# A change to a kernel

A Trainium2 kernel in raw Bass. Each change is traced through the code before it is run; then its result is given, and at the end why.

## The inputs

The reference program's inputs, by name, type and shape:

~~~text
x: float32 [512, 1024]
src: int32 [8192]
dst: int32 [8192]
L0_gnn_W_hh: float32 [2048, 1024]
L0_gnn_b_hh: float32 [1024]
L0_gnn_W_oo: float32 [2048, 1024]
L0_gnn_b_oo: float32 [1024]
L0_gnn_W_ho: float32 [2048, 1024]
L0_gnn_b_ho: float32 [1024]
L0_gnn_W_a: float32 [1024, 1]
L0_gnn_b_a: float32 [1]
L0_gnn_W_hn: float32 [2048, 1024]
L0_gnn_b_hn: float32 [1024]
L0_gnn_W_on: float32 [2048, 1024]
L0_gnn_b_on: float32 [1024]
L1_gnn_W: float32 [1024, 1024]
L1_gnn_b: float32 [1024]
~~~

## The kernel

This version passes the check below. Parts that the changes do not touch are left out, as marked.

~~~python
from contextlib import ExitStack
import concourse.bass as bass
from concourse import mybir
P = 128
FB = 512
KB = 1024
ALU = mybir.AluOpType
ACT = mybir.ActivationFunctionType
AX = mybir.AxisListType
# ... lines 10 to 15 stand in the diff
NH = 128
EPS = 1e-5
BIG = 1e30
def gnn_kernel(nc, x, src, dst, W_hh, b_hh, W_oo, b_oo, W_ho, b_ho, W_a, b_a,
               W_hn, b_hn, W_on, b_on, W1, b1, out):
    N, D = x.shape
    E = src.shape[0]
    NM = N // P
    KT = D // P
    NN = D // FB
    ET = E // P
    T_HH, T_OO = E_HH // P, E_OO // P
    T_HO = ET - T_HH - T_OO
    EARLY = T_HH + T_OO
    assert NM == 4 and KT == 8 and NN == 2 and N == FB and NH == P
    with ExitStack() as ctx:
        def sem(name):
            return ctx.enter_context(nc.semaphore(name))
# ... lines 34 to 36 left out
        def sb(name, shape, dt, size=None, over=None, shift=0):
            width = mybir.dt.size(dt)
            for n in shape[1:]:
                width *= n
            if over is None:
                off = at.get("end", BASE)
                at["end"] = off + -(-(size or width) // 32) * 32
            else:
                off = at[over] + shift
            at[name] = off
            return nc.alloc_sbuf_tensor_at(name, shape, dt, offset=off)
        actT_h = sb("actT_h", [P, KT, N], F32R)
        actT_l = sb("actT_l", [P, KT, N], F32R)
        hrow = sb("hrow", [P, NM, D], F32)
        ring_h = sb("ring_h", [P, KT, FB], F32R)
# ... lines 52 to 79 stand in the diff
        rstd = sb("rstd", [P, NM], F32)
        mx3 = sb("mx3", [P, 3, NM], F32)
# ... lines 82 to 85 left out
        rowid = sb("rowid", [P, NM], F32)
        ones = sb("ones", [P, 1], F32)
        var_e = sb("var_e", [P, NM], F32)
        rs_in = sb("rs_in", [P, NM], F32)
        rs_root = sb("rs_root", [P, NM], F32)
        rs_t = sb("rs_t", [P, NM], F32)
# ... lines 92 to 102 stand in the diff
        adj_h = sb("adj_h", [P, NM, N], F32R, over="logit_d")
        adj_l = sb("adj_l", [P, NM, N], F32R, over="count_d")
# ... lines 105 to 120 stand in the diff
        s_slot = sem("w_slots_free")
        s_afree = sem("a_banks_free")
# ... lines 123 to 129 stand in the diff
        s_rsin = sem("rsqrt_input")
        s_root = sem("square_roots")
        s_h = sem("h_rows")
        s_norm = sem("h_normed")
        s_tp = sem("transposed_banks")
# ... lines 135 to 142 stand in the diff
        s_oh = sem("onehots_ready")
        s_ohu = sem("onehot_slots_free")
        s_kind = sem("kind_counted")
        s_kfree = sem("kind_banks_free")
# ... lines 147 to 160 left out
        s_out = sem("out_rows")
        s_outst = [sem(f"out_stored{i}") for i in range(2 * NM)]
        def passes(hi, lo, mh, ml):
# ... lines 164 to 177 stand in the diff
            for t, (w, _) in enumerate(KINDS):
                with sp.Fori(0, 2) as half:
                    for n in range(NN):
                        for k in range(KT):
                            load(w, half * D, n, (half * NN + n) + t * 2 * NN, k)
            q = CH_EDGE
            for w, row, n, _ in NODE[0] + NODE[1]:
# ... lines 185 to 196 stand in the diff
                    sp.wait_ge(s_out, i + 1)
                    sp.dma_start(out[m * P:(m + 1) * P, n * FB:(n + 1) * FB], topsum[:, m, n * FB:(n + 1) * FB]).then_inc(s_outst[i], 16)
            for i in range(2 * NM):
                sp.wait_ge(s_outst[i], 16)
        @block.gpsimd
# ... lines 202 to 245 stand in the diff
            pool.wait_ge(s_hr_l, NM)
            for m in range(NM):
                pool.dma_start(hrow[:, m, :], x[m * P:(m + 1) * P, :]).then_inc(s_xr[m], 16)
        UPD = [(0, 0), (0, 1), (1, 0), (2, 0), (3, 0), (1, 1), (2, 1), (3, 1)]
        UPD_CHUNK = [0, 1, 2, 2, 2, 3, 3, 3]
        def chunk_done(eng, q):
# ... lines 252 to 268 stand in the diff
                nc.scalar.activation(hrow[:, m, :], hrow[:, m, :], ACT.Relu).then_inc(s_h, 1)
            def high(dst, b, count):
                act.wait_ge(s_tp, count)
                nc.scalar.copy(dst, ps[:, b, :]).then_inc(s_th, 1)
            for k in range(KT):
                high(actT_h[:, k, :], k, k + 1)
            def round_w(q, k):
                act.wait_ge(s_raw[k % RAW], (q * 2 + k // RAW) * 16 + 16)
                act.wait_ge(s_slot, q * KT + k + 1)
                nc.scalar.copy(ring_h[:, k, :], raw[:, k % RAW, :]).then_inc(s_high, 1)
            def copy_a(t, n, m):
                b = n * NM + m
                chunk_done(act, t * 4 + n)
                if b >= 2:
                    act.wait_ge(s_ast[m % 2], t * 64 + (b // 2) * 16)
                nc.scalar.copy(stage[:, m % 2, :], ps[:, b, :]).then_inc(s_afree, 1)
                act.wait_ge(s_afree, t * 8 + b + 1)
                act.dma_start(tab_a[bass.ds(t * N + m * P, P), n * FB:(n + 1) * FB], stage[:, m % 2, :]).then_inc(s_ast[m % 2], 16)
            def store_b(t, n, m):
                b = n * NM + m
                if b < 2:
                    act.wait_ge(s_ast[m % 2], t * 64 + 64)
                act.wait_ge(s_bfree, t * 8 + 8 + b + 1)
                act.dma_start(tab_b[bass.ds(t * N + m * P, P), n * FB:(n + 1) * FB], stage[:, 2 + m % 2, :]).then_inc(s_bst[m % 2], 16)
            def chunk(q, n, also=None):
                for k in range(KT):
                    round_w(q, k)
                    if also and k % 2 == 1:
                        also(n, k // 2)
# ... lines 298 to 310 left out
            for c in range(4):
                chunk(q + c, c)
            q += 4
            act.wait_ge(s_edge, ET + GB)
            for m in range(NM):
                nc.scalar.copy(hrow_h[:, m, :], hrow[:, m, :]).then_inc(s_hr_h, 1)
            act.wait_ge(s_mx, 1)
            for t in range(3):
# ... lines 319 to 334 stand in the diff
            for i, (m, n) in enumerate(UPD):
# ... lines 336 to 375 stand in the diff
                return mm
            def chunk(q, n, ms, bank_free=None):
                for k in range(KT):
                    pe.wait_ge(s_low, RAW + q * KT + k + 1)
                    for m in ms:
                        if k == 0 and bank_free:
                            bank_free(n, m)
                        for i, (w, v) in enumerate(passes(actT_h[:, k, m * P:(m + 1) * P], actT_l[:, k, m * P:(m + 1) * P],
                                                          ring_h[:, k, :], ring_l[:, k, :])):
                            mm = nc.tensor.matmul(ps[:, n * NM + m, :], w, v, start=(k == 0 and i == 0),
                                                  stop=(k == KT - 1 and i == 2))
                    mm.then_inc(s_slot, 1)
            with pe.Fori(0, 3) as t:
                for n in range(NN):
                    chunk(t * 4 + n, n, range(NM), lambda n, m: pe.wait_ge(s_bfree, t * 8 + n * NM + m + 1))
                for n in range(NN):
# ... lines 392 to 420 stand in the diff
                chunk(q + c, n, ms)
            q += 4
            pe.wait_ge(s_top, 8)
            pe.wait_ge(s_att, 1)
            for k in range(NM):
                for m in range(NM):
                    mm = nc.tensor.transpose(ps[:, k, m * P:(m + 1) * P], logit_d[:, 0, m, k * P:(k + 1) * P], ident[:, :])
                mm.then_inc(s_tp, 1)
            pe.wait_ge(s_adj, 1)
            for m in range(NM):
# ... lines 431 to 437 stand in the diff
                    pe.wait_ge(s_dinv, 1)
                    for m in range(NM):
                        for k in range(NM):
                            mm = nc.tensor.matmul(ps[:, 5, m:m + 1], adj[:, k, m * P:(m + 1) * P], dinv[:, k:k + 1], start=(k == 0), stop=(k == NM - 1))
                    mm.then_inc(s_deg, 1)
                if f == 5:
                    pe.wait_ge(s_dinv, 2)
# ... lines 445 to 464 stand in the diff
            dve.sem_inc(s_bfree, 8)
            dve.sem_inc(s_edge, GB)
            chain = [0]
            def step(ins):
                chain[0] += 1
# ... lines 470 to 482 stand in the diff
                roots[0] += 1
                nc.vector.tensor_copy(rs_in[:, :], val).then_inc(s_rsin, 1)
                dve.wait_ge(s_rsin, roots[0])
                dve.wait_ge(s_root, roots[0])
                step(nc.vector.reciprocal(out, rs_root[:, :]))
                step(nc.vector.tensor_tensor(rs_t[:, :], out, out, ALU.mult))
                step(nc.vector.tensor_tensor(rs_t[:, :], rs_t[:, :], rs_in[:, :], ALU.mult))
                step(nc.vector.tensor_scalar(rs_t[:, :], rs_t[:, :], -0.5, 1.5, ALU.mult, ALU.add))
                return nc.vector.tensor_tensor(out, out, rs_t[:, :], ALU.mult)
            def row_stats(m, row):
                for i in range(2):
                    ins = nc.vector.bn_stats(stats[:, m, i, :], row[:, i * FB:(i + 1) * FB])
                step(ins)
                step(nc.vector.bn_aggr(mv[:, m, :], stats[:, m, :, :].rearrange("p a b -> p (a b)")))
            def row_scales():
                step(nc.vector.tensor_scalar(var_e[:, :], mv[:, :, 1], EPS, None, ALU.add))
                step(rsqrt(rstd[:, :], var_e[:, :]))
            def norm(m, src_row, dst_row):
# ... lines 501 to 510 stand in the diff
            for k in range(KT):
                low(actT_l[:, k, :], actT_h[:, k, :], k, k + 1)
            def low_w(q, k):
                dve.wait_ge(s_high, q * KT + k + 1)
                nc.vector.tensor_tensor(ring_l[:, k, :], raw[:, k % RAW, :], f32(ring_h[:, k, :]), ALU.subtract).then_inc(s_low, 1)
            def copy_b(t, n, m):
                b = n * NM + m
                chunk_done(dve, t * 4 + 2 + n)
# ... lines 519 to 533 stand in the diff
                    low_w(4 + n, k)
# ... lines 535 to 546 stand in the diff
                for m in range(NM):
# ... lines 548 to 597 stand in the diff
            q = CH_EDGE
            for c in range(1, 4):
                for k in range(KT):
                    low_w(q + c, k)
            q += 4
            step(nc.vector.tensor_tensor(adj[:, :, :], count_d[:, 0, :, :], count_d[:, 1, :, :], ALU.add))
            step(nc.vector.tensor_tensor(adj[:, :, :], adj[:, :, :], count_d[:, 2, :, :], ALU.add))
            for k in range(NM):
                ins = nc.vector.scalar_tensor_tensor(out=adj[:, k, :], in0=iota_f[:, :], scalar=rowid[:, k:k + 1],
                                                     in1=adj[:, k, :], op0=ALU.is_equal, op1=ALU.add)
            ins.then_inc(s_adj, 1)
            for t in range(3):
                dve.wait_ge(s_exp, NM * (t + 1))
                ins = nc.vector.tensor_tensor(logit_d[:, t, :, :], logit_d[:, t, :, :], count_d[:, t, :, :], ALU.mult)
# ... lines 612 to 617 left out
            for k in range(NM):
                ins = nc.vector.tensor_scalar(logit_d[:, 0, k, :], logit_d[:, 0, k, :], rden[:, k:k + 1], None, ALU.mult)
            ins.then_inc(s_att, 1)
            dve.wait_ge(s_hr_h, NM)
            for m in range(NM):
                nc.vector.tensor_tensor(hrow_l[:, m, :], hrow[:, m, :], f32(hrow_h[:, m, :]), ALU.subtract).then_inc(s_hr_l, 1)
            dve.wait_ge(s_bias2, 48)
            for i, (m, n) in enumerate(UPD):
# ... lines 626 to 635 stand in the diff
            nc.vector.tensor_tensor(adj_l[:, :, :], adj[:, :, :], f32(adj_h[:, :, :]), ALU.subtract).then_inc(s_adjs, 1)
            for k in range(KT):
# ... lines 638 to 648 stand in the diff
                nc.vector.tensor_tensor(topsum[:, m, c], topsum[:, m, c], ps[:, n * NM + m, :], ALU.add).then_inc(s_bsum, 1)
            q += 4
            for i, (m, n) in enumerate(UPD):
                dve.wait_ge(s_brelu, i + 1)
# ... lines 653 to 658 stand in the diff
                row_stats(m, hrow[:, m, :])
            row_scales()
            for m in range(NM):
                step(norm(m, hrow[:, m, :], topsum[:, m, :]))
                nc.vector.tensor_scalar(topsum[:, m, :], topsum[:, m, :], 0.0, dinv[:, m:m + 1], ALU.max, ALU.mult).then_inc(s_norm, 1)
            for m in range(NM):
# ... lines 665 to 683 stand in the diff
    import numpy as _np
# ... lines 685 to 697 left out
~~~

## The check

Each version is built for the chip and then run in the instruction-level simulator with its race detector on. The run must end, and the outputs must be finite and agree with the reference within bounds. A version can fail by a data race, a semaphore race, a deadlock, NaN or inf, wrong values, a read of memory that it has not written, or a refusal by the build. The simulator fills memory that was never written with NaN and refuses most reads of bytes that still belong to an earlier tile.

## Change 1, to the kernel above

~~~diff
--- before.py
+++ after.py
@@ -10,6 +10,8 @@
 F32 = mybir.dt.float32
 F32R = mybir.dt.float32r
 U16 = mybir.dt.uint16
+BF16 = mybir.dt.bfloat16
+FP16 = mybir.dt.float16
 I32 = mybir.dt.int32
 U32 = mybir.dt.uint32
 E_HH, E_OO = 256, 1280
@@ -52,28 +54,33 @@
         ring_l = sb("ring_l", [P, KT, FB], F32R)
         RAW = 4
         raw = sb("raw", [P, RAW, FB], F32)
-        GB = 4
-        gath_a = sb("gath_a", [P, GB, D], F32)
-        gath_b = sb("gath_b", [P, GB, D], F32)
+        GB = 8
+        gath = sb("gath", [P, GB, D], F32)
         logit_d = sb("logit_d", [P, 3, NM, N], F32)
         count_d = sb("count_d", [P, 3, NM, N], U16)
-        onehot = sb("onehot", [P, 2, 4, N], F32R)
+        topsum = sb("topsum", [P, NM, D], F32)
+        onehot = sb("onehot", [P, 2, 4, N], BF16, over="topsum", shift=2 * NM * D)
         stage = sb("stage", [P, 4, FB], F32)
         bias3 = sb("bias3", [P, 3, D], F32)
         wa_b = sb("wa_b", [P, D], F32)
-        iota_f = sb("iota_f", [P, N], F32)
+        iota_f = sb("iota_f", [P, N], FP16)
         ident = sb("ident", [P, P], F32)
-        zeros_r = sb("zeros_r", [P, N], F32R)
-        rows_i = sb("rows_i", [ET, 2, P], I32)
-        rows_f = sb("rows_f", [ET, 2, P], F32)
-        node_f = sb("node_f", [P, ET, 2], F32)
-        tabl_f = sb("tabl_f", [P, ET, 2], F32)
+        zeros_r = sb("zeros_r", [P, N], BF16)
+        rows_i = sb("rows_i", [ET, 2, P], I32, over="topsum")
+        rows_f = sb("rows_f", [ET, 3, P], F32, over="topsum", shift=8 * P)
+        span = sb("span", [ET, 2], F32)
+        span_b = sb("span_b", [ET, 2], F32)
+        base = sb("base", [ET, 1], F32)
+        span_i = sb("span_i", [1, 2, ET], I32)
+        node_f = sb("node_f", [P, ET, 3], F32)
+        tabl_f = sb("tabl_f", [P, ET, 2], F32, over="topsum", shift=20 * P)
         tabl_i = sb("tabl_i", [P, ET, 2], U32)
         tabl_s = sb("tabl_s", [P, GB, 2], U32)
         lg = sb("lg", [P, ET], F32)
         lgb = sb("lgb", [P, ET], F32)
-        lgh = sb("lgh", [P, ET], F32R)
-        lgl = sb("lgl", [P, ET], F32)
+        lgr = sb("lgr", [P, ET], F32)
+        lgp = sb("lgp", [P, 3, ET], BF16)
+        lgs = sb("lgs", [P, 3, ET], F32)
         ba = sb("ba", [P, 1], F32)
         stats = sb("stats", [P, NM, 2, 6], F32)
         mv = sb("mv", [P, NM, 2], F32)
@@ -92,11 +99,9 @@
         dinv = sb("dinv", [P, NM], F32)
         wrow = sb("wrow", [P, NM], F32)
         assert at["end"] <= nc.sbuf_usable_end, at["end"] - nc.sbuf_usable_end
-        w1row = sb("w1row", [P, KT, D], F32, over="gath_b")
-        w1t_s = sb("w1t_s", [P, 4, FB], F32, over="onehot")
-        hrow_h = sb("hrow_h", [P, NM, D], F32R, over="gath_a")
-        hrow_l = sb("hrow_l", [P, NM, D], F32R, over="gath_b")
-        topsum = sb("topsum", [P, NM, D], F32, over="onehot")
+        hrow_h = sb("hrow_h", [P, NM, D], F32R, over="gath")
+        hrow_l = sb("hrow_l", [P, NM, D], F32R, over="gath", shift=4 * NM * D)
+        w1row = sb("w1row", [P, 4, D], F32, over="logit_d", shift=4 * NM * N)
         attT_h = sb("attT_h", [P, NM, N], F32R, over="logit_d", shift=4 * NM * N)
         attT_l = sb("attT_l", [P, NM, N], F32R, over="logit_d", shift=8 * NM * N)
         adj = sb("adj", [P, NM, N], F32, over="stage")
@@ -105,16 +110,12 @@
         ps = ctx.enter_context(nc.psum_tensor("ps", [P, 8, FB], F32))
         tab_a = nc.dram_tensor("tab_a", [3 * N, D], F32).ap()
         tab_b = nc.dram_tensor("tab_b", [3 * N, D], F32).ap()
-        w1t = nc.dram_tensor("w1t", [D, D], F32).ap()
         s_x = [sem(f"x_loaded{m}") for m in range(NM)]
         s_idx = sem("edges_loaded")
         s_const = sem("consts_loaded")
         s_bias = sem("bias_loaded")
         s_bias2 = sem("bias2_loaded")
         s_w1row = sem("w1_loaded")
-        s_w1t = sem("w1t_banks")
-        s_w1e = sem("w1t_copied")
-        s_w1st = [sem(f"w1t_stored{i}") for i in range(4)]
         s_raw = [sem(f"raw_loaded{i}") for i in range(RAW)]
         s_high = sem("w_high_ready")
         s_low = sem("w_low_ready")
@@ -123,7 +124,6 @@
         s_bfree = sem("b_banks_free")
         s_ast = [sem(f"a_stored{i}") for i in range(2)]
         s_bst = [sem(f"b_stored{i}") for i in range(2)]
-        s_esum = sem("edge_sums")
         s_pool = sem("pool_chain")
         s_gconst = sem("consts_made")
         s_v = sem("vector_chain")
@@ -135,8 +135,12 @@
         s_th = sem("transposed_high")
         s_tl = sem("transposed_low")
         s_idxT = sem("edges_transposed")
+        s_spanok = sem("edge_blocks_ready")
         s_idxok = sem("edges_ready")
+        s_ga = [sem(f"gathered_src{i}") for i in range(GB)]
         s_g = [sem(f"gathered{i}") for i in range(GB)]
+        s_cdone = sem("counts_ready")
+        s_ccopy = sem("counts_copied")
         s_edge = sem("gather_slots_free")
         s_stg = sem("index_staged")
         s_seen = sem("index_seen")
@@ -164,14 +168,18 @@
             return ((hi, mh), (hi, ml), (lo, mh))
         block = ctx.enter_context(nc.Block())
         KINDS = ((W_ho, b_ho), (W_oo, b_oo), (W_hh, b_hh))
+        TILES = (T_HO, T_OO, T_HH)
         CH_EDGE = 3 * 2 * NN
         NODE = [[(w, r, n, ms) for w, ms in ((W_hn, (0,)), (W_on, (1, 2, 3))) for n in range(NN)] for r in (0, D)]
-        LAST = [(w1t, 0, n, (0, 1, 2, 3)) for n in range(NN)]
+        TP_H = KT
+        TP_ATT = TP_H + NM
+        TP_Z = TP_ATT + KT
+        TP_W1 = TP_Z + KT
+        TP_G = TP_W1 + KT
         @block.sync
         def _(sp):
             for m in range(NM):
-                sp.dma_start(gath_a[:, m, :], x[m * P:(m + 1) * P, :]).then_inc(s_x[m], 16)
-            sp.dma_start(w1row[:, :, :], W1.rearrange("(o p) i -> p o i", p=P)).then_inc(s_w1row, 16)
+                sp.dma_start(gath[:, m, :], x[m * P:(m + 1) * P, :]).then_inc(s_x[m], 16)
             def load(w, row, n, q, k):
                 sp.wait_ge(s_low, q * KT + k + 1)
                 sp.dma_start(raw[:, k % RAW, :], w[bass.ds(row + k * P, P), n * FB:(n + 1) * FB]).then_inc(s_raw[k % RAW], 16)
@@ -185,12 +193,9 @@
                 for k in range(KT):
                     load(w, row, n, q, k)
                 q += 1
-            for i in range(4):
-                sp.wait_ge(s_w1st[i], 16 * 4)
-            for w, row, n, _ in LAST:
-                for k in range(KT):
-                    load(w, row, n, q, k)
-                q += 1
+            for n in range(NN):
+                sp.wait_ge(s_tp, TP_Z if n == 0 else TP_W1)
+                sp.dma_start(w1row[:, :, :], W1[n * FB:(n + 1) * FB, :].rearrange("(o p) i -> p o i", p=P)).then_inc(s_w1row, 16)
             for n in range(NN):
                 for m in range(NM):
                     i = n * NM + m
@@ -202,44 +207,63 @@
         def _(pool):
             for j, e in enumerate((src, dst)):
                 rows = e.rearrange("(t p) -> t p", p=P)
-                pool.dma_start(rows_i[0:T_HO, j, :], rows[EARLY:ET, :]).then_inc(s_idx, 16)
-                pool.dma_start(rows_i[T_HO:ET, j, :], rows[0:EARLY, :]).then_inc(s_idx, 16)
+                to = 0
+                for first, n in ((EARLY, T_HO), (T_HH, T_OO), (0, T_HH)):
+                    pool.dma_start(rows_i[to:to + n, j, :], rows[first:first + n, :]).then_inc(s_idx, 16)
+                    to += n
+            nc.gpsimd.iota(iota_f[:, :], [[1, N]], base=0, channel_multiplier=0,
+                           allow_small_or_imprecise_dtypes=True).then_inc(s_gconst, 1)
+            nc.gpsimd.memset(zeros_r[:, :], 0.0).then_inc(s_gconst, 1)
+            nc.gpsimd.memset(ident[:, :], 0.0).then_inc(s_pool, 1)
+            pool.wait_ge(s_pool, 1)
+            nc.gpsimd.affine_select(out=ident[:, :], in_=ident[:, :], compare_op=ALU.not_equal, fill=1.0,
+                                    base=0, pattern=[[-1, P]], channel_multiplier=1).then_inc(s_gconst, 1)
+            nc.gpsimd.iota(rowid[:, :], [[P, NM]], base=0, channel_multiplier=1,
+                           allow_small_or_imprecise_dtypes=True).then_inc(s_gconst, 1)
+            nc.gpsimd.memset(ones[:, :], 1.0).then_inc(s_gconst, 1)
+            for m in range(NM):
+                pool.wait_ge(s_x[m], 16)
             pool.dma_start(wa_b[:, :], W_a.rearrange("d a -> a d").partition_broadcast(P)).then_inc(s_const, 16)
             pool.dma_start(ba[:, :], b_a.rearrange("(a d) -> a d", a=1).partition_broadcast(P)).then_inc(s_const, 16)
             for t, (_, b) in enumerate(KINDS):
                 pool.dma_start(bias3[:, t, :], b.rearrange("(a d) -> a d", a=1).partition_broadcast(P)).then_inc(s_bias, 16)
-            nc.gpsimd.memset(ident[:, :], 0.0).then_inc(s_pool, 1)
-            pool.wait_ge(s_pool, 1)
-            nc.gpsimd.affine_select(out=ident[:, :], in_=ident[:, :], compare_op=ALU.not_equal, fill=1.0,
-                                    base=0, pattern=[[-1, P]], channel_multiplier=1).then_inc(s_gconst, 1)
-            nc.gpsimd.iota(iota_f[:, :], [[1, N]], base=0, channel_multiplier=0,
-                           allow_small_or_imprecise_dtypes=True).then_inc(s_gconst, 1)
-            nc.gpsimd.iota(rowid[:, :], [[P, NM]], base=0, channel_multiplier=1,
-                           allow_small_or_imprecise_dtypes=True).then_inc(s_gconst, 1)
-            nc.gpsimd.memset(ones[:, :], 1.0).then_inc(s_gconst, 1)
-            nc.gpsimd.memset(zeros_r[:, :].bitcast(F32), 0.0).then_inc(s_gconst, 1)
             pool.wait_ge(s_idxok, 1)
-            def gather(q, s, rows):
+            def gather_src(q, s, kinds):
                 pool.wait_ge(s_edge, q + 1)
                 nc.gpsimd.tensor_copy(tabl_s[:, s, :], tabl_i[:, bass.ds(q, 1), :].rearrange("p a b -> p (a b)")).then_inc(s_stg, 1)
                 pool.wait_ge(s_stg, q + 1)
                 pool.sem_inc(s_seen, 1)
-                for j, (buf, tab) in enumerate(((gath_a, tab_a), (gath_b, tab_b))):
-                    pool.indirect_dma_start(out=buf[:, s, :], out_offset=None, in_=tab[0:rows, :],
-                                            in_offset=bass.IndirectOffsetOnAxis(ap=tabl_s[:, s, j:j + 1], axis=0)
-                                            ).then_inc(s_g[s], 16)
-            for i in range(2):
-                pool.wait_ge(s_ast[i], 16 * 4)
-                pool.wait_ge(s_bst[i], 16 * 4)
+                pool.indirect_dma_start(out=gath[:, s, :], out_offset=None, in_=tab_a[0:kinds * N, :],
+                                        in_offset=bass.IndirectOffsetOnAxis(ap=tabl_s[:, s, 0:1], axis=0)).then_inc(s_ga[s], 16)
+            def gather_dst(s, u, kinds):
+                pool.wait_ge(s_ga[s], u * 16 + 16)
+                pool.sem_inc(s_seen, 1)
+                pool.indirect_dma_start(out=gath[:, s, :], out_offset=None, in_=tab_b[0:kinds * N, :],
+                                        in_offset=bass.IndirectOffsetOnAxis(ap=tabl_s[:, s, 1:2], axis=0),
+                                        compute_op=ALU.add).then_inc(s_g[s], 16)
+            def gather_run(first, n, kinds, s0=0):
+                for i in range(n):
+                    gather_src(first + i, s0 + i, kinds)
+                    if i:
+                        gather_dst(s0 + i - 1, (first + i - 1) // GB, kinds)
+                gather_dst(s0 + n - 1, (first + n - 1) // GB, kinds)
+            def tables_landed(kinds):
+                for i in range(2):
+                    pool.wait_ge(s_ast[i], 64 * kinds)
+                    pool.wait_ge(s_bst[i], 64 * kinds)
+            tables_landed(1)
             with pool.Fori(0, T_HO // GB) as i:
                 for s in range(GB):
-                    gather(i * GB + s, s, N)
-            for i in range(2):
-                pool.wait_ge(s_ast[i], 16 * 12)
-                pool.wait_ge(s_bst[i], 16 * 12)
-            with pool.Fori(T_HO // GB, ET // GB) as i:
-                for s in range(GB):
-                    gather(i * GB + s, s, 3 * N)
+                    gather_src(i * GB + s, s, 1)
+                    if s:
+                        gather_dst(s - 1, i, 1)
+                gather_dst(GB - 1, i, 1)
+            gather_run(T_HO // GB * GB, T_HO % GB, 1)
+            tables_landed(2)
+            gather_run(T_HO, GB - T_HO % GB, 2, T_HO % GB)
+            gather_run(ET - GB, T_HO + T_OO - (ET - GB), 2)
+            tables_landed(3)
+            gather_run(T_HO + T_OO, T_HH, 3, (T_HO + T_OO) % GB)
             pool.wait_ge(s_bfree, 8 + 3 * 8)
             for t, b in enumerate((b_hn, b_on, b1)):
                 pool.dma_start(bias3[:, t, :], b.rearrange("(a d) -> a d", a=1).partition_broadcast(P)).then_inc(s_bias2, 16)
@@ -252,17 +276,12 @@
             eng.wait_ge(s_slot, KT + q * KT + KT)
         @block.scalar
         def _(act):
-            for b in range(NN * KT):
-                n, k = b // KT, b % KT
-                act.wait_ge(s_w1t, b + 1)
-                if b >= 4:
-                    act.wait_ge(s_w1st[b % 4], 16 * (b // 4))
-                nc.scalar.copy(w1t_s[:, b % 4, :], ps[:, b % 8, :]).then_inc(s_w1e, 1)
-                act.wait_ge(s_w1e, b + 1)
-                act.dma_start(w1t[k * P:(k + 1) * P, n * FB:(n + 1) * FB], w1t_s[:, b % 4, :]).then_inc(s_w1st[b % 4], 16)
             def root(i):
                 act.wait_ge(s_rsin, i + 1)
                 nc.scalar.activation(rs_root[:, :], rs_in[:, :], ACT.Sqrt).then_inc(s_root, 1)
+            for i in range(3):
+                act.wait_ge(s_cdone, i + 1)
+                nc.scalar.copy(count_d[:, i, :, :], ps[:, 0:NM, :]).then_inc(s_ccopy, 1)
             root(0)
             for m in range(NM):
                 act.wait_ge(s_norm, m + 1)
@@ -319,16 +338,13 @@
                 for k in range(NM):
                     nc.scalar.activation(logit_d[:, t, k, :], logit_d[:, t, k, :], ACT.Exp,
                                          bias=nmx[:, k:k + 1]).then_inc(s_exp, 1)
-            done = KT
             for k in range(NM):
-                high(attT_h[:, k, :], k, done + k + 1)
-            done += NM
+                high(attT_h[:, k, :], k, TP_H + k + 1)
             act.wait_ge(s_adj, 1)
             root(1)
             nc.scalar.copy(adj_h[:, :, :], adj[:, :, :]).then_inc(s_adjs, 1)
             for k in range(KT):
-                high(actT_h[:, k, :], k, done + k + 1)
-            done += KT
+                high(actT_h[:, k, :], k, TP_ATT + k + 1)
             for c in range(4):
                 chunk(q + c, c)
             q += 4
@@ -336,40 +352,74 @@
                 act.wait_ge(s_bsum, i + 1)
                 v = topsum[:, m, n * FB:(n + 1) * FB]
                 nc.scalar.activation(v, v, ACT.Relu).then_inc(s_brelu, 1)
+            def high_w1(q, k, b, count):
+                act.wait_ge(s_tp, count)
+                act.wait_ge(s_slot, q * KT + k + 1)
+                nc.scalar.copy(ring_h[:, k, :], ps[:, b, :]).then_inc(s_high, 1)
+            for k in range(KT):
+                high_w1(q, k, k, TP_Z + k + 1)
             root(2)
             for m in range(NM):
                 act.wait_ge(s_norm, NM + m + 1)
                 nc.scalar.copy(hrow_h[:, m, :], topsum[:, m, :]).then_inc(s_hr_h, 1)
-            for n in range(1):
-                chunk(q, 0)
-            for k in range(KT):
-                high(actT_h[:, k, :], k, done + k + 1)
-            chunk(q + 1, 1)
+            for k in range(KT):
+                high(actT_h[:, k, :], k, TP_W1 + k + 1)
+            for k in range(KT):
+                high_w1(q + 1, k, NM + k % NM, TP_G + k + 1)
         @block.tensor
         def _(pe):
             pe.sem_inc(s_slot, KT)
             pe.sem_inc(s_ohu, 2)
             pe.wait_ge(s_gconst, 5)
-            pe.wait_ge(s_w1row, 16)
-            for b in range(NN * KT):
-                n, k = b // KT, b % KT
-                if b >= 8:
-                    pe.wait_ge(s_w1e, b - 7)
-                for o in range(4):
-                    mm = nc.tensor.transpose(ps[:, b % 8, o * P:(o + 1) * P], w1row[:, n * 4 + o, k * P:(k + 1) * P], ident[:, :])
-                mm.then_inc(s_w1t, 1)
-            pe.wait_ge(s_w1e, NN * KT)
             pe.wait_ge(s_idxT, 1)
+            for j in range(3):
+                nc.tensor.transpose(ps[:, 7, j * ET:(j + 1) * ET], rows_f[:, j, :], ident[0:ET, 0:ET])
             for j in range(2):
-                mm = nc.tensor.transpose(ps[:, 7, j * ET:(j + 1) * ET], rows_f[:, j, :], ident[0:ET, 0:ET])
+                mm = nc.tensor.transpose(ps[0:1, 6, j * ET:(j + 1) * ET], span_b[:, j:j + 1], ident[0:ET, 0:ET])
             mm.then_inc(s_idxT, 1)
-            pe.wait_ge(s_idxok, 1)
+            pe.wait_ge(s_spanok, 1)
+            def accumulate(q, s, parts, stop=False):
+                pe.wait_ge(s_oh, oh_seen[0] + q + 1)
+                lo = pe.value_load(span_i[0:1, 0, bass.ds(q, 1)], min_val=0, max_val=NM - 1)
+                hi = pe.value_load(span_i[0:1, 1, bass.ds(q, 1)], min_val=0, max_val=NM - 1)
+                def block(j):
+                    for i in range(parts):
+                        mm = nc.tensor.matmul(ps[:, bass.ds(lo + j, 1), :].rearrange("p a n -> p (a n)"),
+                                              onehot[:, s, 1 + i, j * P:(j + 1) * P], onehot[:, s, 0, :],
+                                              start=False, stop=False, skip_group_check=True)
+                    return mm
+                with pe.If(hi > lo):
+                    for j in range(1, NM):
+                        block(j)
+                block(0).then_inc(s_ohu, 1)
+            oh_seen = [0]
+            def open_banks():
+                for b in range(7):
+                    nc.tensor.matmul(ps[:, b, :], zeros_r[:, 0:P], zeros_r[:, :], start=True, stop=False, skip_group_check=True)
+            def close_banks(done):
+                for b in range(7):
+                    mm = nc.tensor.matmul(ps[:, b, :], zeros_r[:, 0:P], zeros_r[:, :], start=False, stop=True, skip_group_check=True)
+                mm.then_inc(done, 1)
+            def all_tiles(parts, free, done):
+                q0 = 0
+                for kind, tiles in enumerate(TILES):
+                    if kind:
+                        pe.wait_ge(free, kind)
+                    open_banks()
+                    with pe.Fori(0, tiles // 2) as i:
+                        for s in range(2):
+                            accumulate(i * 2 + q0 + s, s, parts)
+                    close_banks(done)
+                    q0 += tiles
+            all_tiles(1, s_ccopy, s_cdone)
+            oh_seen[0] = ET
+            pe.wait_ge(s_ccopy, 3)
             pe.wait_ge(s_h, NM)
             for k in range(KT):
                 for m in range(NM):
                     mm = nc.tensor.transpose(ps[:, k, m * P:(m + 1) * P], hrow[:, m, k * P:(k + 1) * P], ident[:, :])
                 mm.then_inc(s_tp, 1)
-            pe.wait_ge(s_tl, KT)
+            pe.wait_ge(s_tl, TP_H)
             def product(b, pairs):
                 for i, (w, v) in enumerate(pairs):
                     mm = nc.tensor.matmul(ps[:, b, :], w, v, start=(i == 0), stop=(i == len(pairs) - 1))
@@ -392,29 +442,7 @@
                     chunk(t * 4 + 2 + n, n, range(NM), lambda n, m: pe.wait_ge(s_afree, t * 8 + n * NM + m + 1))
             pe.wait_ge(s_afree, 24)
             pe.wait_ge(s_bfree, 8 + 24)
-            def tile_counts(q, s, stop=False):
-                pe.wait_ge(s_oh, q + 1)
-                for k in range(NM):
-                    c = slice(k * P, (k + 1) * P)
-                    nc.tensor.matmul(ps[:, k, :], onehot[:, s, 1, c], onehot[:, s, 0, :], start=False, stop=stop, skip_group_check=True)
-                    nc.tensor.matmul(ps[:, 4 + k, :], onehot[:, s, 2, c], onehot[:, s, 0, :], start=False, stop=False, skip_group_check=True)
-                    mm = nc.tensor.matmul(ps[:, 4 + k, :], onehot[:, s, 3, c], onehot[:, s, 0, :], start=False, stop=stop, skip_group_check=True)
-                mm.then_inc(s_ohu, 1)
-            def open_banks(kind):
-                if kind:
-                    pe.wait_ge(s_kfree, kind)
-                for b in range(8):
-                    nc.tensor.matmul(ps[:, b, :], zeros_r[:, 0:P], zeros_r[:, :], start=True, stop=False, skip_group_check=True)
-            q0 = 0
-            for kind, tiles in enumerate((T_HO, T_HH, T_OO)):
-                open_banks(kind)
-                if tiles > 2:
-                    with pe.Fori(0, tiles // 2 - 1) as i:
-                        for s in range(2):
-                            tile_counts(i * 2 + q0 + s, s)
-                tile_counts(q0 + tiles - 2, 0)
-                tile_counts(q0 + tiles - 1, 1, stop=True)
-                q0 += tiles
+            all_tiles(3, s_kfree, s_kind)
             pe.wait_ge(s_kfree, 3)
             q = CH_EDGE
             for c, (_, _, n, ms) in enumerate(NODE[0]):
@@ -431,7 +459,7 @@
                 for k in range(NM):
                     mm = nc.tensor.matmul(ps[:, 4, m:m + 1], adj[:, k, m * P:(m + 1) * P], ones[:, :], start=(k == 0), stop=(k == NM - 1))
             mm.then_inc(s_deg, 1)
-            pe.wait_ge(s_tl, KT + NM)
+            pe.wait_ge(s_tl, TP_ATT)
             pe.wait_ge(s_hr_l, NM)
             for f in range(KT):
                 if f == NM:
@@ -445,20 +473,35 @@
                 c = slice(f * P, (f + 1) * P)
                 product(f, [p for k in range(NM) for p in passes(hrow_h[:, k, c], hrow_l[:, k, c], attT_h[:, k, :], attT_l[:, k, :])]
                         ).then_inc(s_tp, 1)
-            pe.wait_ge(s_tl, 2 * KT + NM)
+            pe.wait_ge(s_tl, TP_Z)
             for c, (_, _, n, ms) in enumerate(NODE[1]):
                 chunk(q + c, n, ms)
             q += 4
+            def w1_transposed(k, b):
+                for o in range(4):
+                    mm = nc.tensor.transpose(ps[:, b, o * P:(o + 1) * P], w1row[:, o, k * P:(k + 1) * P], ident[:, :])
+                mm.then_inc(s_tp, 1)
+            pe.wait_ge(s_w1row, 16)
             pe.wait_ge(s_bsum, 8)
+            for k in range(KT):
+                w1_transposed(k, k)
             pe.wait_ge(s_adjs, 2)
             pe.wait_ge(s_hr_l, 2 * NM)
             for f in range(KT):
                 c = slice(f * P, (f + 1) * P)
+                pe.wait_ge(s_low, RAW + q * KT + f + 1)
                 product(f, [p for k in range(NM) for p in passes(hrow_h[:, k, c], hrow_l[:, k, c], adj_h[:, k, :], adj_l[:, k, :])]
                         ).then_inc(s_tp, 1)
-            pe.wait_ge(s_tl, 3 * KT + NM)
-            for c, (_, _, n, ms) in enumerate(LAST):
-                chunk(q + c, n, ms)
+            pe.wait_ge(s_w1row, 32)
+            for k in range(NM):
+                pe.wait_ge(s_tl, TP_Z + NM + k + 1)
+                w1_transposed(k, NM + k)
+            pe.wait_ge(s_tl, TP_Z + KT)
+            chunk(q, 0, range(NM))
+            for k in range(NM, KT):
+                pe.wait_ge(s_low, RAW + (q + 1) * KT + k - NM + 1)
+                w1_transposed(k, k)
+            chunk(q + 1, 0, range(NM), lambda n, m: pe.wait_ge(s_out, m + 1))
         @block.vector
         def _(dve):
             dve.sem_inc(s_low, RAW)
@@ -470,13 +513,32 @@
                 ins.then_inc(s_v, 1)
                 dve.wait_ge(s_v, chain[0])
             f32 = lambda ap: ap.bitcast(F32)
-            dve.wait_ge(s_idx, 64)
-            nc.vector.tensor_copy(rows_f[:, :, :], rows_i[:, :, :]).then_inc(s_idxT, 1)
+            dve.wait_ge(s_idx, 96)
+            step(nc.vector.tensor_copy(rows_f[:, 0:2, :], rows_i[:, :, :]))
+            nc.vector.tensor_reduce(span[:, 0:1], rows_f[:, 1, :], AX.X, ALU.min)
+            step(nc.vector.tensor_reduce(span[:, 1:2], rows_f[:, 1, :], AX.X, ALU.max))
+            step(nc.vector.tensor_scalar(span_b[:, :], span[:, :], float(P), None, ALU.is_ge))
+            for b in range(2, NM):
+                step(nc.vector.scalar_tensor_tensor(out=span_b[:, :], in0=span[:, :], scalar=float(b * P),
+                                                    in1=span_b[:, :], op0=ALU.is_ge, op1=ALU.add))
+            step(nc.vector.tensor_scalar(base[:, :], span_b[:, 0:1], float(P), None, ALU.mult))
+            nc.vector.tensor_scalar(rows_f[:, 2, :], rows_f[:, 1, :], base[:, 0:1], None, ALU.subtract).then_inc(s_idxT, 1)
             dve.wait_ge(s_idxT, 2)
-            step(nc.vector.tensor_copy(node_f[:, :, :].rearrange("p t j -> p j t"),
-                                       ps[:, 7, 0:2 * ET].rearrange("p (j t) -> p j t", j=2)))
-            for a, b, t in ((0, T_HO, 0), (T_HO, T_HO + T_HH, 2), (T_HO + T_HH, ET, 1)):
-                step(nc.vector.tensor_scalar(tabl_f[:, a:b, :], node_f[:, a:b, :], float(t * N), None, ALU.add))
+            nc.vector.tensor_copy(span_i[:, :, :], ps[0:1, 6, 0:2 * ET].rearrange("p (j t) -> p j t", j=2))
+            nc.vector.tensor_copy(node_f[:, :, :].rearrange("p t j -> p j t"),
+                                  ps[:, 7, 0:3 * ET].rearrange("p (j t) -> p j t", j=3)).then_inc(s_spanok, 1)
+            dve.wait_ge(s_spanok, 1)
+            def count_onehots(q, s):
+                dve.wait_ge(s_ohu, q + 1)
+                c = bass.ds(q, 1)
+                nc.vector.tensor_scalar(onehot[:, s, 0, :], iota_f[:, :], node_f[:, c, 0], None, ALU.is_equal)
+                nc.vector.tensor_scalar(onehot[:, s, 1, :], iota_f[:, :], node_f[:, c, 2], None, ALU.is_equal).then_inc(s_oh, 1)
+            dve.wait_ge(s_gconst, 5)
+            with dve.Fori(0, ET // 2) as i:
+                for s in range(2):
+                    count_onehots(i * 2 + s, s)
+            for a, b, t in ((0, T_HO, 0), (T_HO, T_HO + T_OO, 1), (T_HO + T_OO, ET, 2)):
+                step(nc.vector.tensor_scalar(tabl_f[:, a:b, :], node_f[:, a:b, 0:2], float(t * N), None, ALU.add))
             nc.vector.tensor_copy(tabl_i[:, :, :], tabl_f[:, :, :]).then_inc(s_idxok, 1)
             roots = [0]
             def rsqrt(out, val):
@@ -501,10 +563,10 @@
                 return nc.vector.tensor_scalar(dst_row, src_row, mv[:, m, 0:1], rstd[:, m:m + 1], ALU.subtract, ALU.mult)
             for m in range(NM):
                 dve.wait_ge(s_x[m], 16)
-                row_stats(m, gath_a[:, m, :])
+                row_stats(m, gath[:, m, :])
             row_scales()
             for m in range(NM):
-                norm(m, gath_a[:, m, :], hrow[:, m, :]).then_inc(s_norm, 1)
+                norm(m, gath[:, m, :], hrow[:, m, :]).then_inc(s_norm, 1)
             def low(dst, high, b, count):
                 dve.wait_ge(s_th, count)
                 nc.vector.tensor_tensor(dst, ps[:, b, :], f32(high), ALU.subtract).then_inc(s_tl, 1)
@@ -519,15 +581,18 @@
                 if 8 * t + b >= 2:
                     dve.wait_ge(s_bst[m % 2], t * 64 + (b // 2) * 16)
                 nc.vector.tensor_tensor(stage[:, 2 + m % 2, :], ps[:, b, :], bias3[:, t, n * FB:(n + 1) * FB], ALU.add).then_inc(s_bfree, 1)
-            def edge(q, s, u):
-                dve.wait_ge(s_g[s], u * 32 + 32)
-                nc.vector.tensor_tensor(gath_a[:, s, :], gath_a[:, s, :], gath_b[:, s, :], ALU.add).then_inc(s_esum, 1)
-                dve.wait_ge(s_esum, q + 1)
-                nc.vector.scalar_tensor_tensor(out=gath_b[:, s, :], in0=gath_a[:, s, :], scalar=0.0, in1=wa_b[:, :],
-                                               op0=ALU.max, op1=ALU.mult, accum_out=lg[:, bass.ds(q, 1)]).then_inc(s_edge, 1)
+            def edge(q):
+                s = q % GB
+                dve.wait_ge(s_g[s], q // GB * 16 + 16)
+                nc.vector.scalar_tensor_tensor(out=gath[:, s, :], in0=gath[:, s, :], scalar=0.0, in1=wa_b[:, :],
+                                               op0=ALU.max, op1=ALU.mult, accum_out=lg[:, q:q + 1]).then_inc(s_edge, 1)
             with dve.Fori(0, 4) as q:
                 for k in range(KT):
                     low_w(q, k)
+            for t in range(3):
+                dve.wait_ge(s_ccopy, t + 1)
+                step(nc.vector.tensor_scalar(logit_d[:, t, :, :], count_d[:, t, :, :], 1.0, None, ALU.max))
+                nc.vector.reciprocal(logit_d[:, t, :, :], logit_d[:, t, :, :])
             dve.wait_ge(s_bias, 48)
             for n in range(NN):
                 for k in range(KT):
@@ -535,12 +600,14 @@
                     if k % 2:
                         copy_b(0, n, k // 2)
             dve.wait_ge(s_const, 32)
+            e = 0
             for j, q0 in enumerate((6, 8, 10)):
                 for n in range(NN):
                     for k in range(KT):
                         low_w(q0 + n, k)
-                        e = (2 * j + n) * KT + k
-                        edge(e, e % GB, e // GB)
+                        for _ in range(2 if k in (3, 7) else 1):
+                            edge(e)
+                            e += 1
                         if j == 1 and k % 2:
                             copy_b(1, n, k // 2)
             for n in range(NN):
@@ -548,50 +615,51 @@
                     copy_b(2, n, m)
             for k in range(KT):
                 low_w(CH_EDGE, k)
-            for e in range(6 * KT, T_HO):
-                edge(e, e % GB, e // GB)
             def split_logits(a, b):
                 dve.wait_ge(s_edge, GB + b)
-                step(nc.vector.tensor_scalar(lgb[:, a:b], lg[:, a:b], ba[:, 0:1], None, ALU.add))
-                step(nc.vector.tensor_copy(lgh[:, a:b], lgb[:, a:b]))
-                step(nc.vector.tensor_tensor(lgl[:, a:b], lgb[:, a:b], f32(lgh[:, a:b]), ALU.subtract))
-            def onehots(q, s):
-                dve.wait_ge(s_ohu, q + 1)
+                step(nc.vector.tensor_scalar(lgr[:, a:b], lg[:, a:b], ba[:, 0:1], None, ALU.add))
+                for i in range(3):
+                    step(nc.vector.tensor_copy(lgp[:, i, a:b], lgr[:, a:b]))
+                    if i < 2:
+                        step(nc.vector.tensor_tensor(lgr[:, a:b], lgr[:, a:b], lgp[:, i, a:b], ALU.subtract))
+                step(nc.vector.tensor_copy(lgs[:, :, a:b], lgp[:, :, a:b]))
+            def logit_onehots(q, s):
+                dve.wait_ge(s_ohu, q + (ET + 1))
                 c = bass.ds(q, 1)
                 nc.vector.tensor_scalar(onehot[:, s, 0, :], iota_f[:, :], node_f[:, c, 0], None, ALU.is_equal)
-                nc.vector.tensor_scalar(onehot[:, s, 1, :], iota_f[:, :], node_f[:, c, 1], None, ALU.is_equal)
-                nc.vector.tensor_scalar(onehot[:, s, 2, :], iota_f[:, :], node_f[:, c, 1], f32(lgh[:, c]), ALU.is_equal, ALU.mult)
-                nc.vector.tensor_scalar(onehot[:, s, 3, :], iota_f[:, :], node_f[:, c, 1], lgl[:, c], ALU.is_equal, ALU.mult).then_inc(s_oh, 1)
-            def copy_kind(order, t):
-                dve.wait_ge(s_ohu, 2 + (T_HO, T_HO + T_HH, ET)[order])
-                step(nc.vector.tensor_copy(count_d[:, t, :, :], ps[:, 0:4, :]))
-                step(nc.vector.tensor_scalar(adj[:, :, :], count_d[:, t, :, :], 1.0, None, ALU.max))
-                step(nc.vector.reciprocal(adj[:, :, :], adj[:, :, :]))
-                nc.vector.tensor_tensor(logit_d[:, t, :, :], ps[:, 4:8, :], adj[:, :, :], ALU.mult).then_inc(s_kfree, 1)
-                dve.wait_ge(s_kfree, order + 1)
+                for i in range(3):
+                    ins = nc.vector.tensor_scalar(onehot[:, s, 1 + i, :], iota_f[:, :], node_f[:, c, 2], lgs[:, i, c],
+                                                  ALU.is_equal, ALU.mult)
+                ins.then_inc(s_oh, 1)
+            def copy_kind(t):
+                dve.wait_ge(s_kind, t + 1)
+                nc.vector.tensor_tensor(logit_d[:, t, :, :], ps[:, 0:NM, :], logit_d[:, t, :, :], ALU.mult).then_inc(s_kfree, 1)
+                dve.wait_ge(s_kfree, t + 1)
                 step(nc.vector.tensor_scalar(adj[:, :, :], count_d[:, t, :, :], 0.0, -BIG, ALU.is_equal, ALU.mult))
-                step(nc.vector.tensor_tensor(logit_d[:, t, :, :], logit_d[:, t, :, :], adj[:, :, :], ALU.add))
-                step(nc.vector.tensor_reduce(mx3[:, t, :], logit_d[:, t, :, :], AX.X, ALU.max))
+                for k in range(NM):
+                    ins = nc.vector.tensor_tensor_reduce(out=logit_d[:, t, k, :], in0=logit_d[:, t, k, :], in1=adj[:, k, :],
+                                                         scale=1.0, scalar=-BIG, op0=ALU.add, op1=ALU.max,
+                                                         accum_out=mx3[:, t, k:k + 1])
+                step(ins)
             split_logits(0, T_HO)
-            with dve.Fori(0, 3) as i:
-                for u in range(4):
-                    edge(i * 4 + T_HO + u, u, i + T_HO // GB)
-                    for v in range(4):
-                        onehots(i * 16 + u * 4 + v, v % 2)
-            for q in range(48, T_HO):
-                onehots(q, q % 2)
+            with dve.Fori(0, T_HO // 2) as i:
+                for s in range(2):
+                    logit_onehots(i * 2 + s, s)
+            while e < ET:
+                edge(e)
+                e += 1
             for i in range(2):
                 dve.wait_ge(s_ast[i], 16 * 12)
                 dve.wait_ge(s_bst[i], 16 * 12)
             split_logits(T_HO, ET)
-            copy_kind(0, 0)
-            for q in range(T_HO, T_HO + T_HH):
-                onehots(q, q % 2)
-            copy_kind(1, 2)
-            with dve.Fori(0, T_OO // 2) as i:
-                for s in range(2):
-                    onehots(i * 2 + T_HO + T_HH + s, s)
-            copy_kind(2, 1)
+            q0 = T_HO
+            for t in (1, 2):
+                first = q0
+                copy_kind(t - 1)
+                for q in range(first, first + TILES[t]):
+                    logit_onehots(q, q % 2)
+                q0 += TILES[t]
+            copy_kind(2)
             step(nc.vector.tensor_tensor(mx[:, :], mx3[:, 0, :], mx3[:, 1, :], ALU.max))
             step(nc.vector.tensor_tensor(mx[:, :], mx[:, :], mx3[:, 2, :], ALU.max))
             nc.vector.tensor_scalar(nmx[:, :], mx[:, :], -1.0, None, ALU.mult).then_inc(s_mx, 1)
@@ -626,10 +694,8 @@
                 chunk_done(dve, CH_EDGE + UPD_CHUNK[i])
                 c = slice(n * FB, (n + 1) * FB)
                 nc.vector.tensor_tensor(topsum[:, m, c], ps[:, n * NM + m, :], bias3[:, 0 if m == 0 else 1, c], ALU.add).then_inc(s_top, 1)
-            done = KT
             for k in range(NM):
-                low(attT_l[:, k, :], attT_h[:, k, :], k, done + k + 1)
-            done += NM
+                low(attT_l[:, k, :], attT_h[:, k, :], k, TP_H + k + 1)
             dve.wait_ge(s_deg, 1)
             rsqrt(dinv[:, :], ps[:, 4, 0:NM]).then_inc(s_dinv, 1)
             dve.wait_ge(s_adjs, 1)
@@ -638,11 +704,13 @@
                 if k == NM:
                     dve.wait_ge(s_deg, 2)
                     nc.vector.tensor_copy(wrow[:, :], ps[:, 5, 0:NM]).then_inc(s_dinv, 1)
-                low(actT_l[:, k, :], actT_h[:, k, :], k, done + k + 1)
-            done += KT
+                low(actT_l[:, k, :], actT_h[:, k, :], k, TP_ATT + k + 1)
             for c in range(4):
                 for k in range(KT):
                     low_w(q + c, k)
+            def low_w1(q, k, b):
+                dve.wait_ge(s_high, q * KT + k + 1)
+                nc.vector.tensor_tensor(ring_l[:, k, :], ps[:, b, :], f32(ring_h[:, k, :]), ALU.subtract).then_inc(s_low, 1)
             for i, (m, n) in enumerate(UPD):
                 chunk_done(dve, q + UPD_CHUNK[i])
                 c = slice(n * FB, (n + 1) * FB)
@@ -653,6 +721,8 @@
                 dve.wait_ge(s_xr[m], 16)
                 c = slice(n * FB, (n + 1) * FB)
                 nc.vector.tensor_tensor(hrow[:, m, c], hrow[:, m, c], topsum[:, m, c], ALU.add).then_inc(s_x1, 1)
+            for k in range(KT):
+                low_w1(q, k, k)
             dve.wait_ge(s_x1, 8)
             dve.wait_ge(s_dinv, 2)
             for m in range(NM):
@@ -665,19 +735,21 @@
                 dve.wait_ge(s_hr_h, NM + m + 1)
                 nc.vector.tensor_tensor(hrow_l[:, m, :], topsum[:, m, :], f32(hrow_h[:, m, :]), ALU.subtract).then_inc(s_hr_l, 1)
             for k in range(KT):
-                low_w(q, k)
-            for k in range(KT):
-                low(actT_l[:, k, :], actT_h[:, k, :], k, done + k + 1)
-            for k in range(KT):
-                low_w(q + 1, k)
-            for n in range(NN):
+                low(actT_l[:, k, :], actT_h[:, k, :], k, TP_Z + k + 1)
+            for k in range(NM):
+                low_w1(q + 1, k, NM + k)
+            def outputs(n):
                 c = slice(n * FB, (n + 1) * FB)
                 chunk_done(dve, q + n)
                 for m in range(NM):
                     step(nc.vector.scalar_tensor_tensor(out=topsum[:, m, c], in0=bias3[:, 2, c], scalar=wrow[:, m:m + 1],
-                                                        in1=ps[:, n * NM + m, :], op0=ALU.mult, op1=ALU.add))
+                                                        in1=ps[:, m, :], op0=ALU.mult, op1=ALU.add))
                     nc.vector.scalar_tensor_tensor(out=topsum[:, m, c], in0=topsum[:, m, c], scalar=dinv[:, m:m + 1],
                                                    in1=hrow[:, m, c], op0=ALU.mult, op1=ALU.add).then_inc(s_out, 1)
+            outputs(0)
+            for k in range(NM, KT):
+                low_w1(q + 1, k, k)
+            outputs(1)
 _INS = ['x', 'src', 'dst', 'L0_gnn_W_hh', 'L0_gnn_b_hh', 'L0_gnn_W_oo', 'L0_gnn_b_oo', 'L0_gnn_W_ho', 'L0_gnn_b_ho',
         'L0_gnn_W_a', 'L0_gnn_b_a', 'L0_gnn_W_hn', 'L0_gnn_b_hn', 'L0_gnn_W_on', 'L0_gnn_b_on', 'L1_gnn_W', 'L1_gnn_b']
 def kernel(**inputs):
~~~

### Trace

1. Hunks, in the diff's order.
- BF16 and FP16 names are added.
- SBUF: one `gath` with 8 slots; `topsum` allocated, with `onehot` (BF16), `rows_i`, `rows_f` and `tabl_f` over it; `iota_f` FP16; `zeros_r` BF16; `span*`, `base`, `lgr/lgp/lgs` new; `w1row` over `logit_d`.
- The DRAM table `w1t` and its semaphores go; `s_spanok`, `s_ga`, `s_cdone`, `s_ccopy` come.
- Sync: W1 is loaded in two halves, gated on `s_tp`.
- Pool: edge order HO, OO, HH; gather from `tab_a`, then accumulating gather from `tab_b`.
- Scalar: count copies, `high_w1`.
- Tensor: `accumulate` with `value_load` and `If`; `all_tiles` run twice; W1 transposes near the end.
- Vector: spans, two one-hot phases, new edge placement, `copy_kind`, `low_w1`, `outputs`.

2. Sizes. T_HH = 2, T_OO = 10. The old loops handle 48 HO tiles and a remainder, with T_HO a multiple of 4 and 12 tiles after. T_HO = 52, ET = 64 fits all of it and is used below.

3. Do the overlays on `topsum` (16384 bytes) collide? `rows_i` 0..1024, `rows_f` 1024..2560 (shift 8*P), `tabl_f` 2560..3072 (20*P), `onehot` 8192..16384 (2*4*512*2 bytes). They are disjoint. `topsum` is first written after chunk 12 and later, which PE issues after `s_kfree` 3, so every one-hot is consumed. SBUF does not grow: the old 16384-byte `onehot` is replaced by `topsum`, `rows_*` now lie over `topsum`, and `iota_f`, `zeros_r` shrink.

4. Edge order. Rows 12..63 go to 0..51, rows 2..11 to 52..61, rows 0..1 to 62..63. Six DMAs give 96, as `dve.wait_ge(s_idx, 96)` asks. Table offsets 0, N, 2N match `KINDS` ho, oo, hh and `TILES`.

5. Spans. `span_b` counts thresholds 128, 256, 384 passed, so it is the block of min and max dst. `base` is lo*128, and `rows_f[:, 2, :]` is dst minus base. Example: lo = 1, hi = 3; blocks 0..3 go to banks 1..4, and block 3 is all zero. Can a bank be left unopened? With `hi > lo`, lo is at most 2, so the bank is at most 5; seven are opened. With hi = lo only block 0 is written. The result holds for any dst order.

6. Who writes `span_i` before `value_load`? PE transposes `span_b` to `ps[0:1, 6, ...]`, raises `s_idxT` to 2; DVE copies to int32, then copies `node_f` and raises `s_spanok`. The DVE queue is strict FIFO, and PE waits on `s_spanok`. The `[ET, 1]` input with an ET-square identity gives `[1, ET]`. Closed.

7. One-hot slots. Phase one: tile q waits `s_ohu` at q+1; the start is 2, so tile q-2 is finished. Last, q = 63: 64 = 2 + 62. Phase two: q + 65 = 2 + 64 + (q - 1), again tile q-2. PE waits for `s_oh` at 64 + q + 1. Loops are 26, 5, 1 pairs, so parity agrees with `q % 2`. Integers to 511 are exact in FP16; one-hot times a bf16 logit piece is exact, and three pieces keep about fp32 precision.

8. PSUM handover in counts. `close_banks` raises `s_cdone`; ACT copies banks 0..3; PE waits `s_ccopy` 1, 2 before reopening, and 3 before the hrow transposes. Phase two does the same with `s_kind` and `s_kfree`. `start=True` over 128 partitions and 512 columns defines every bank. ACT counts come before `root(0)`, and DVE issues all count one-hots before the first rsqrt, so no cycle arises.

9. Gathers. Loop q = 0..47, then 48..51 in slots 0..3, 52..55 in 4..7, 56..61 in 0..5, 62..63 in 6..7. `s_edge >= q+1` with start 8 means edge q-8 has finished. May the accumulate race the plain gather? The Trainium skill's DMA page says an accumulating DMA must wait for the earlier DMA's semaphore; `pool.wait_ge(s_ga[s], u * 16 + 16)` does that: q = 48 waits 112 after six rounds of 16. Accumulate is issued from Pool, as that page demands. `edge` waits `s_g[s]` at the same count. The x rows in slots 0..3 are read by the norms, on which every table depends.

10. Can the edges deadlock the weight pipeline? DVE does 10 per chunk: 0..19, 20..39, 40..59. Edge 52 follows `low_w(11, 2)` and needs both kind-1 tables. `copy_b(1, ...)` ends with chunk 9. The ACT calls of `store_b` are left out. In the passing code edge 0 follows `low_w(6, 0)` and already needs all kind-0 stores, so those do not depend on later lows; the same placement per kind puts the kind-1 stores four chunks later, with slack of more than a chunk. Edges 60..63 come after all lows of chunk 12 and need kinds 1 and 2 only. The printed lines show no cycle.

11. `logit_d` now holds reciprocals of counts from early on. The last `reciprocal` has no wait of its own, but later `step` waits on the same in-order queue precede `copy_kind`. Count 0 gives sum 0 times 1, then -BIG is added. `adj` over `stage` is first written after the 192 waits on `s_ast` and `s_bst`. `tensor_tensor_reduce` takes SBUF f32 operands with max seeded by -BIG; the Trainium skill does not say more of that form.

12. W1 loads. `w1row` covers `logit_d` bytes 8192..24576, where `attT_h/l` live. The first load waits `s_tp` 20: 8 transposes, 4 attention, 8 products that read attT. The second waits 28, after the eight W1 transposes. `adj_h` uses 0..8192 only.

13. Chunk 20. PE transposes into banks 0..7 after `s_bsum` 8. ACT waits `s_tp` 21+k and `s_slot` 161+k, which is chunk 19 step k done. DVE `low_w1` follows `s_high`. The product into bank f waits `s_low` 165+f, so both readers are finished with it.

14. Chunk 21. Banks 4..7 get W1 transposes after `s_tl` 25+k, when DVE has read bank 4+k; `s_tp` becomes 37..40. Banks 4..7 again for k = 4..7 after `low_w1(21, k-4)`; `s_tp` 41..44 equals TP_G+k+1. ACT's bank `NM + k % NM` is k there. Chunk 21 rewrites bank m after `s_out >= m+1`, which follows the read in `outputs(0)`. DVE does lows 0..3, outputs(0), lows 4..7; ACT needs `s_slot` from chunk 20 only. No cycle.

15. `s_th` and `s_tl` totals: 8, 12, 20, 28; the ring copies use `s_high`, so `low(..., TP_Z + k + 1)` is right. `s_gconst` still reaches 5.

16. Weighing: every followed wait closes. The riskiest new access is the accumulating gather over `gath`, closed by the `s_ga` wait; the remaining doubt lies in the left-out `store_b` placement and the builder's view of the PE `If` with register-addressed PSUM output. The forecast is a pass.

Verdict before the run: it passes the check (chance of passing: 82 in 100).

### Result

The version passed the check.

## Why change 1 passed

A near version failed with a data race:

~~~text
RaceCondition: Single-core race (core 0)
WRITE(onehot_59) without proper synchronization with prior op READ(onehot_59) which is PE instruction #13, but this WRITE is only synchronized with PE instructions through #5.
Prior Instruction I-2123 :  PE Matmult out=[dt.float32@ps_set:R[PE_tmp_2121][[4096, 128], [1, 512]]] in=[dt.bfloat16@onehot_59_set:[[4096, 128], [1, 512]], dt.bfloat16@onehot_59_set+512:[[4096, 128], [1, 128]]] start_tensor_calc=False stop_tensor_calc=False tile_size=(128, 128) tile_position=(0, 0) 
[cut]
~~~

From that version to this one:

~~~diff
--- before.py
+++ after.py
@@ -385,12 +385,12 @@
                 def block(j):
                     for i in range(parts):
-                        nc.tensor.matmul(ps[:, bass.ds(lo + j, 1), :].rearrange("p a n -> p (a n)"),
-                                         onehot[:, s, 1 + i, j * P:(j + 1) * P], onehot[:, s, 0, :],
-                                         start=False, stop=False, skip_group_check=True)
-                block(0)
+                        mm = nc.tensor.matmul(ps[:, bass.ds(lo + j, 1), :].rearrange("p a n -> p (a n)"),
+                                              onehot[:, s, 1 + i, j * P:(j + 1) * P], onehot[:, s, 0, :],
+                                              start=False, stop=False, skip_group_check=True)
+                    return mm
                 with pe.If(hi > lo):
                     for j in range(1, NM):
                         block(j)
-                pe.nop().then_inc(s_ohu, 1)
+                block(0).then_inc(s_ohu, 1)
             oh_seen = [0]
             def open_banks():
~~~

The place that could most easily have broken is the release of a `onehot` slot. DVE rewrites slot s after `dve.wait_ge(s_ohu, q + 1)`, so each `s_ohu` increment must mean that PE has finished reading tile q's slot.

In the near version `block(0)` came first, then the `If`, and `pe.nop().then_inc(s_ohu, 1)` gave the signal. The PSUM page states the deciding rule: a nop runs on the sequencer, which waits only until earlier instructions are dispatched, so its increment is no completion signal. The message agrees. The named read takes `onehot_59` at offsets 0 and +512, which is slot 0, part 1, columns 0 to 127, so it is a `block(0)` matmul. It is PE #13, while the DVE write was ordered only through PE #5.

In this version `block` returns its last matmul and `block(0).then_inc(s_ohu, 1)` stands after the `If`. The increment is attached to the last matmul that reads the slot, whether or not the branch is taken. The TensorE page says matmuls complete in program order, so this increment also covers blocks 1 to 3 inside the `If`.

On a chip. No chip run of this version is shown, and a pass in the simulator leaves that open.

The trace in hindsight. The forecast was right. 

Step 7 carries the case: its arithmetic (start 2, wait q+1, hence tile q-2 released) is correct, but it takes for granted that an increment means the matmuls are complete. It never looks at which instruction carries `s_ohu`, and step 16 names the accumulating gather as the riskiest access instead.

Step 2 picks T_HO = 52 by inference. Step 10 rests on the left-out `store_b` calls. The pass settles, for the simulator, step 10's deadlock doubt and step 16's doubt whether the build accepts the `If` with register-addressed PSUM output.

To carry over. When a change puts PE matmuls under a branch and a semaphore frees their operand slot, check that the increment sits on a matmul issued last on both paths, or on an explicit drain, not on a trailing nop with no wait or drain before it.
